# A change to a kernel

A Trainium2 kernel in raw Bass for eight cores. Each change is traced through the code before it is run; then its result is given, and at the end why.

## The inputs

From the reference program:

~~~python
kernel_name = 'mk_adj_resnorm_d1_adj_256_132656'
_drawn_inputs = setup_inputs
def setup_inputs(seed: int = 0):
    np.random.seed(seed)
    _w = jnp.asarray
    def _rec_inputs():
        import jax
        import jax.numpy as jnp
        _gk = jax.random.key(seed)
        x = -0.0005207 + 1.001 * jax.random.normal(jax.random.fold_in(_gk, 1), (8192, 256), jnp.float32)
        _w = (1.0 + jnp.arange(8192, dtype=jnp.float32)) ** -0.5
        _w = _w / _w.mean()
        _pij = jnp.clip(0.000488281 * _w[:, None] * _w[None, :], 0.0, 1.0)
        _a = jax.random.uniform(jax.random.fold_in(_gk, 2), (8192, 8192)) < _pij
        adj = _a.astype(jnp.int32)
        return x, adj
    x, adj = _rec_inputs()
    def _L0_gnn_setup():
        import jax, jax.numpy as jnp
        import numpy as np
        N, IN_DIM, OUT_DIM = (8192, 256, 256)
        NEG_INF = -1000000000.0
        key = jax.random.key(seed)
        k1, k2, k3, k4 = jax.random.split(key, 4)
        X = jax.random.normal(k1, (N, IN_DIM), dtype=jnp.float32)
        A = jax.random.randint(k2, (N, N), 0, 2).astype(jnp.int32)
        W_fc = jax.random.normal(k3, (IN_DIM, OUT_DIM), dtype=jnp.float32) * (1.0 / np.sqrt(IN_DIM))
        b_fc = jnp.zeros((OUT_DIM,), dtype=jnp.float32)
        w_att = jax.random.normal(k4, (2 * OUT_DIM,), dtype=jnp.float32) * (1.0 / np.sqrt(2 * OUT_DIM))
        b_att = jnp.zeros((), dtype=jnp.float32)
        return {'X': X, 'A': A, 'W_fc': W_fc, 'b_fc': b_fc, 'w_att': w_att, 'b_att': b_att}
    _L0_gnn_all = _L0_gnn_setup()
    _L0_gnn_in = {k: v for k, v in _L0_gnn_all.items() if k in ('W_fc', 'b_fc', 'w_att', 'b_att', )}
    del _L0_gnn_all
    return {
        "x": x,
        "adj": adj,
        "L0_gnn_W_fc": _L0_gnn_in["W_fc"],
        "L0_gnn_b_fc": _L0_gnn_in["b_fc"],
        "L0_gnn_w_att": _L0_gnn_in["w_att"],
        "L0_gnn_b_att": _L0_gnn_in["b_att"],
    }
def setup_inputs(seed=0):
    import zlib
    import numpy as np
    out = dict(_drawn_inputs(seed))
    spreads = {'L0_gnn_b_fc': (0.0, 0.1)}
    factors = {}
    for name, (base, spread) in spreads.items():
        noise = np.random.default_rng([zlib.crc32(name.encode()), seed]).standard_normal(out[name].shape)
        drawn = base * np.exp(spread * noise) if base else spread * noise
        out[name] = jnp.asarray(drawn.astype(out[name].dtype))
    for name, factor in factors.items():
        out[name] = (out[name] * factor).astype(out[name].dtype)
    return out
~~~

## The kernel

This version passes the check below. Parts that the changes do not touch are left out, as marked.

~~~python
from contextlib import ExitStack, contextmanager
from math import e as EULER, log
import numpy as np
import concourse.bass as bass
from concourse import mybir
F32 = mybir.dt.float32
F16 = mybir.dt.float16
BF16 = mybir.dt.bfloat16
I32 = mybir.dt.int32
ALU = mybir.AluOpType
ACT = mybir.ActivationFunctionType
AX = mybir.AxisListType
CORES = 8
P = 128
N = 8192
D = 256
KD = D // P
ATT = 2 * KD
WT_COLS = tuple(ATT + k * (D + 1) for k in range(KD + 1))
E1 = D + 1
GS = E1 + 1
ROWS = N // CORES
HALVES = 2
IT = ROWS // HALVES // P
RT = HALVES * IT
HW = IT * P
JT = 4
NB = N // P // JT
NT = NB * JT
CW = JT * HW
XW = JT * D
SIDE = 384
SEG_BLOCKS = (1, 1, 2, 3, 3, 3, 3)
SEGS = len(SEG_BLOCKS)
SEG_START = tuple(sum(SEG_BLOCKS[:s]) for s in range(SEGS + 1))
LAST_BLOCKS = 3
TRANSPOSE_STEP, PROJECT_STEP = 1, 3
RAW, MSK, GR = 5, 6, 4
CHUNKS = [(b, h) for b in range(NB - LAST_BLOCKS) for h in range(HALVES)]
CHUNKS += [(b, h) for h in range(HALVES) for b in range(NB - LAST_BLOCKS, NB)]
NCH = len(CHUNKS)
AT = {c: n for n, c in enumerate(CHUNKS)}
OPENED = {AT[(b, 0)]: b for b in range(NB)}
PARTS = 2
WARM_UP, WARM_ON, WARM_LAST = 23, 24, 24
SOURCE_SLOT, BIAS_SLOT, SUM_SLOT, FOLD_SLOT, GUARD_SLOT = 6, 19, 9, 25, 27
ROW_LOADS_AFTER = 15
CONSTANTS = 12
EPS = 1e-5
NEG_INF = -1.0e9
SCALE = 2.0 ** 10
TINY = 2.0 ** -60
RANGE_MAX, SCORE_MAX, W_MAX, VAR_MAX = 8.0, 1024.0, 2.0, 1.0e30
G_MAX, G_MIN, G_SRC, G_W, G_CONST, G_RANGE, G_ROWS = range(7)
GUARDS = G_ROWS + RT
def segment_of(b):
    return max(s for s in range(SEGS) if SEG_START[s] <= b)
def score_slot(q):
    s = segment_of(q)
    first, slots = AT[(SEG_START[s - 1], 0)], 2 * SEG_BLOCKS[s - 1]
    return first + max(0, slots - 3 - (SEG_START[s + 1] - 1 - q))
def top_slot(s):
    return score_slot(SEG_START[s + 1] - 1)
SPREAD_AT = (None, 1, 3, 6, 12, 18, 24)
SPREAD_BANK = (0, 0, 1, 4, 5, 6, 7)
SPREADS = {n: s for s, n in enumerate(SPREAD_AT) if s}
TOTAL_PIECES = ((6, 0, SIDE - E1), (7, SIDE - E1, 2 * (SIDE - E1)), (5, 2 * (SIDE - E1), D))
SCORED_IN = {n: [q for q in range(1, NB) if score_slot(q) == n] for n in range(NCH)}
TOP_STARTS = {top_slot(s): s for s in range(1, SEGS)}
def build(nc, x_nodes, adjT, WT, W_b, out):
    with ExitStack() as ctx:
        def sb(name, shape, dt=F32):
            return ctx.enter_context(nc.sbuf_tensor(name, shape, dt))
        def sem(name):
            return ctx.enter_context(nc.semaphore(name))
        x_all = sb("x_all", [P, NT, D])
        G = sb("G", [P, GR * JT, 2, GS], F16)
# ... lines 78 to 82 left out
        ZT = sb("ZT", [P, 2, D])
# ... lines 84 to 94 left out
        prior = sb("prior", [P, E1])
        s_dst = sb("s_dst", [P, NT])
        s_src = sb("s_src", [P, RT])
        e = sb("e", [P, NT])
        top_part = sb("top_part", [P, SEGS])
        top = sb("top", [P, SEGS])
        shift = sb("shift", [P, 1])
        above = sb("above", [P, NT])
        euler = sb("euler", [P, JT])
        top_drop = sb("top_drop", [P, SEGS])
        rescale = sb("rescale", [P, SEGS])
        guard = sb("guard", [P, G_ROWS])
        limit = sb("limit", [P, G_ROWS])
        within = sb("within", [P, GUARDS])
        held = sb("held", [P, 1])
        wtop = sb("wtop", [P, 4])
        flag = sb("flag", [P, 1], I32)
# ... lines 112 to 121 left out
        banks = ctx.enter_context(nc.psum_tensor("banks", [P, 8, 512], F32))
# ... lines 123 to 127 left out
        x_in = [sem(f"x_in{b}") for b in range(NB)]
# ... lines 129 to 131 left out
        score_set, src_set = sem("score_set"), sem("src_set")
        top_part_set, diag_set, top_mm, top_set = sem("top_part_set"), sem("diag_set"), sem("top_mm"), sem("top_set")
        shift_set, above_set, drop_set = sem("shift_set"), sem("above_set"), sem("drop_set")
        e_set, rescale_set = sem("e_set"), sem("rescale_set")
        den_hi_set, den_set, hi_set, g_set = sem("den_hi_set"), sem("den_set"), sem("hi_set"), sem("g_set")
        mask0_set, mask_set = sem("mask0_set"), sem("mask_set")
        mm_done, tile_done = sem("mm_done"), sem("tile_done")
        rescaled = [sem("rescaled0"), sem("rescaled1")]
        xsum_set, fold_set, prior_mm, prior_set = sem("xsum_set"), sem("fold_set"), sem("prior_mm"), sem("prior_set")
# ... lines 141 to 143 left out
            def __init__(self, path):
                self.zf_set, self.rden_set = sem(path + "_zf_set"), sem(path + "_rden_set")
                self.zt_mm, self.zt_set, self.y_mm = sem(path + "_zt_mm"), sem(path + "_zt_set"), sem(path + "_y_mm")
                self.y_set, self.stats_set, self.mv_set = sem(path + "_y_set"), sem(path + "_stats_set"), sem(path + "_mv_set")
                self.var_set, self.rstd_set, self.shift_set = sem(path + "_var_set"), sem(path + "_rstd_set"), sem(path + "_shift_set")
                self.out_dve, self.out_act = sem(path + "_out_dve"), sem(path + "_out_act")
        fast, slow = Finish("fast"), Finish("slow")
# ... lines 151 to 154 left out
        def mask_made(n, part=PARTS - 1):
            return mask_set, (n - 1) * PARTS + part + 1
        def raw_there(n):
            return raw_in[n % RAW], 16 * (n // RAW + (n % RAW > 0))
        def mask_part(part):
            return slice(part * CW // PARTS, (part + 1) * CW // PARTS)
        def bank(r):
            return banks[:, r, :]
        def side(r):
            return banks[:, r, SIDE:SIDE + P]
        def g_slot(b):
            return G[:, b % GR * JT:(b % GR + 1) * JT, :, :]
        def block_done(b):
            return AT[(b, 1)] + 1
# ... lines 169 to 175 left out
        def transpose_sums(pe, f, r):
            pe.wait_ge(f.zf_set, r + 1)
            for k in range(KD):
                last = nc.tensor.transpose(bank(r)[:, k * P:(k + 1) * P], Zf[:, r % IT, k * P:(k + 1) * P], ident[:, :])
            last.then_inc(f.zt_mm, 1)
        def transposed(act, f, r):
            act.wait_ge(f.zt_mm, r + 1)
            if r >= 2:
                act.wait_ge(f.y_mm, r - 1)
            nc.scalar.activation(ZT[:, r % 2, :], bank(r)[:, 0:D], ACT.Copy).then_inc(f.zt_set, 1)
        def y_bank(r):
            return bank(r)[:, D:2 * D]
        def project(pe, f, r):
            pe.wait_ge(f.zt_set, r + 1)
            for k in range(KD):
                last = nc.tensor.matmul(y_bank(r), ZT[:, r % 2, k * P:(k + 1) * P], Wsb[:, k, :], start=(k == 0), stop=(k == KD - 1))
            last.then_inc(f.y_mm, 1)
        def reciprocal(dve, f, r):
            dve.wait_ge(f.zf_set, r + 1)
            nc.vector.reciprocal(rden[:, r:r + 1], Zf[:, r % IT, D:E1]).then_inc(f.rden_set, 1)
        def residual(dve, f, r):
            dve.wait_ge(f.y_mm, r + 1)
            dve.wait_ge(f.rden_set, r + 1)
            nc.vector.scalar_tensor_tensor(out=y[:, r, :], in0=y_bank(r), scalar=rden[:, r:r + 1],
                                           in1=xb[:, r, :], op0=ALU.mult, op1=ALU.add).then_inc(f.y_set, 1)
        def moments(dve, f, r):
            dve.wait_ge(f.y_set, r + 1)
            nc.vector.bn_stats(stats[:, r, :], y[:, r, :]).then_inc(f.stats_set, 1)
        def deviation(dve, f, r):
            dve.wait_ge(f.stats_set, r + 1)
            nc.vector.bn_aggr(mv[:, r, :], stats[:, r, :]).then_inc(f.mv_set, 1)
        def end_of(dve, f, r):
            residual(dve, f, r)
            moments(dve, f, r)
            deviation(dve, f, r)
        def inverse_deviation(pool, f, r):
            pool.wait_ge(f.mv_set, r + 1)
            nc.gpsimd.tensor_scalar(var[:, r:r + 1], mv[:, r, 1:2], EPS, None, ALU.add).then_inc(f.var_set, 1)
            pool.wait_ge(f.var_set, r + 1)
            nc.gpsimd.tensor_tensor(rstd[:, r:r + 1], var[:, r:r + 1], mhalf[:, :], ALU.pow).then_inc(f.rstd_set, 1)
        def on_act(r):
            return IT <= r < RT - 1
        def mean_shift(pool, f, r):
            pool.wait_ge(f.rstd_set, r + 1)
            nc.gpsimd.tensor_scalar(shift_out[:, r:r + 1], mv[:, r, 0:1], rstd[:, r:r + 1], -1.0, ALU.mult, ALU.mult)\
              .then_inc(f.shift_set, 1)
        def normalise_act(act, f, r):
            act.wait_ge(f.shift_set, r - IT + 1)
            nc.scalar.activation(y[:, r, :], y[:, r, :], ACT.Identity, bias=shift_out[:, r:r + 1],
                                 scale=rstd[:, r:r + 1]).then_inc(f.out_act, 1)
        def normalise_dve(dve, f, r):
            dve.wait_ge(f.rstd_set, r + 1)
            nc.vector.tensor_scalar(y[:, r, :], y[:, r, :], mv[:, r, 0:1], rstd[:, r:r + 1],
                                    ALU.subtract, ALU.mult).then_inc(f.out_dve, 1)
        def store(sp, f, r0, r1, done):
            on_dve = sum(not on_act(r) for r in range(r1))
            if any(not on_act(r) for r in range(r0, r1)):
                sp.wait_ge(f.out_dve, on_dve)
            if r1 > on_dve and any(on_act(r) for r in range(r0, r1)):
                sp.wait_ge(f.out_act, r1 - on_dve)
            sp.dma_start(out[:, r0 * D:r1 * D], y[:, r0:r1, :].rearrange("p r d -> p (r d)")).then_inc(done, 16)
        block = ctx.enter_context(nc.Block())
        @contextmanager
        def general_path(engine, ahead, name):
            again = engine.value_load(flag[0:1, 0:1], min_val=0, max_val=1)
            engine.br_cond(again == 0, name, block.end_bb).branch_hint(ahead)
            with nc.body(name, valid_engines=[engine.engine]):
                yield
                engine.br(block.end_bb)
        @block.sync
        def _(sp):
            ahead = sp.mark_branch_hint_location()
            def load_nodes(q):
                sp.dma_start(x_all[:, q * JT:(q + 1) * JT, :], x_nodes[q].rearrange("p (t d) -> p t d", t=JT))\
                  .then_inc(x_in[q], 16)
            for k, (c0, c1) in enumerate(((0, WT_COLS[1]), (WT_COLS[1], WT_COLS[2]))):
                sp.dma_start(att_WT[:, c0:c1], WT[:, c0:c1]).then_inc(wt_in[k], 16)
            for n, (b, h) in enumerate(CHUNKS):
                if n:
                    for q in SCORED_IN[n]:
                        load_nodes(q)
                if n == RAW:
                    sp.wait_ge(mask0_set, JT)
                elif n > RAW:
                    sp.wait_ge(*mask_made(n - RAW))
                if n == 0:
                    for part in range(2):
                        at = slice(part * CW // 2, (part + 1) * CW // 2)
                        sp.dma_start(raw[:, 0, at], adjT[b, h, :, at]).then_inc(raw0_in[part], 16)
                    for q in SCORED_IN[0]:
                        load_nodes(q)
                else:
                    sp.dma_start(raw[:, n % RAW, :], adjT[b, h]).then_inc(raw_in[n % RAW], 16)
                if n == ROW_LOADS_AFTER:
                    sp.dma_start(row_consts[:, :], W_b).then_inc(consts_in, 16)
            store(sp, fast, 0, IT, stored)
            store(sp, fast, IT, RT - 2, stored)
            store(sp, fast, RT - 2, RT - 1, stored)
            store(sp, fast, RT - 1, RT, stored)
            sp.wait_ge(flag_set, 1)
            sp.wait_ge(stored, 16 * 4)
            with general_path(sp, ahead, "general_sp"):
                for h in range(HALVES):
                    for step in range(2 * NB):
                        n = 2 * NB * h + step
                        if n >= 2:
                            sp.wait_ge(gen_raw_used, n - 1)
                        sp.dma_start(raw[:, n % 2, :], adjT[step % NB, h]).then_inc(gen_raw_in[n % 2], 16)
                store(sp, slow, 0, RT, gen_stored)
                sp.wait_ge(gen_stored, 16)
        @block.gpsimd
        def _(pool):
            ahead = pool.mark_branch_hint_location()
            nc.gpsimd.memset(ones[:, :], 1.0).then_inc(const_set, 1)
            nc.gpsimd.memset(ident[:, :], 0.0).then_inc(const_set, 1)
            pool.wait_ge(const_set, 2)
            nc.gpsimd.affine_select(out=ident[:, :], in_=ident[:, :], compare_op=ALU.not_equal, fill=1.0,
                                    base=0, pattern=[[-1, P]], channel_multiplier=1).then_inc(ident_set, 1)
            nc.gpsimd.memset(step_bias[:, :], -100.0).then_inc(const_set, 1)
            nc.gpsimd.memset(euler[:, :], EULER).then_inc(const_set, 1)
            nc.gpsimd.memset(mhalf[:, :], -0.5).then_inc(const_set, 1)
            nc.gpsimd.memset(prior[:, D:E1], N * TINY).then_inc(const_set, 1)
            for column, bound in ((G_MAX, SCORE_MAX), (G_MIN, SCORE_MAX), (G_SRC, SCORE_MAX),
                                  (G_W, W_MAX), (G_CONST, SCORE_MAX), (G_RANGE, RANGE_MAX)):
                nc.gpsimd.memset(limit[:, column:column + 1], bound).then_inc(const_set, 1)
            pool.wait_ge(const_set, CONSTANTS)
            for s in range(1, SEGS):
                pool.wait_ge(drop_set, s)
                nc.gpsimd.tensor_tensor(rescale[:, s:s + 1], euler[:, 0:1], top_drop[:, s:s + 1], ALU.pow)\
                  .then_inc(rescale_set, 1)
                pool.wait_ge(above_set, s)
                for b in range(SEG_START[s], SEG_START[s + 1]):
                    of_block = slice(b * JT, (b + 1) * JT)
                    nc.gpsimd.tensor_tensor(e[:, of_block], euler[:, :], above[:, of_block], ALU.pow).then_inc(e_set, 1)
            for r in range(RT):
                inverse_deviation(pool, fast, r)
                if on_act(r):
                    mean_shift(pool, fast, r)
            pool.wait_ge(flag_set, 1)
            with general_path(pool, ahead, "general_pool"):
                for h in range(HALVES):
                    pool.wait_ge(gen_top_set, h + 1)
                    nc.gpsimd.partition_all_reduce(gen_peak, gen_top, P, bass.bass_isa.ReduceOp.max).then_inc(gen_max, 1)
                    for r in range(h * IT, (h + 1) * IT):
                        inverse_deviation(pool, slow, r)
# ... lines 321 to 323 left out
        def _(act):
            ahead = act.mark_branch_hint_location()
            def exponentials():
                act.wait_ge(shift_set, 1)
                nc.scalar.activation(e[:, 0:JT], s_dst[:, 0:JT], ACT.Exp, bias=shift[:, 0:1]).then_inc(e_set, 1)
            def high(b):
                act.wait_ge(x_in[b], 16)
                act.wait_ge(e_set, b + 1)
                if b >= GR:
                    act.wait_ge(mm_done, block_done(b - GR))
                for t in range(JT):
                    j = b * JT + t
                    nc.scalar.activation(g_slot(b)[:, t, 0, 0:D], x_all[:, j, :], ACT.Copy, scale=e[:, j:j + 1])\
                      .then_inc(hi_set, 1)
            def rescale_high(s):
                act.wait_ge(rescale_set, s)
                act.wait_ge(mm_done, block_done(SEG_START[s] - 1))
                for r in range(IT, RT):
                    nc.scalar.activation(bank(r)[:, 0:E1], bank(r)[:, 0:E1], ACT.Copy, scale=rescale[:, s:s + 1])\
                      .then_inc(rescaled[1], 1)
            def to_mask(n):
                act.wait_ge(*raw_there(n))
                if n >= MSK:
                    act.wait_ge(mm_done, n - MSK + 1)
                for part in range(PARTS):
                    at = mask_part(part)
                    nc.scalar.activation(mask[:, n % MSK, at], raw[:, n % RAW, at], ACT.Sigmoid, bias=step_bias[:, 0:1],
                                         scale=200.0).then_inc(mask_set, 1)
            act.dma_start(x_all[:, 0:JT, :], x_nodes[0].rearrange("p (t d) -> p t d", t=JT)).then_inc(x_in[0], 16)
            act.wait_ge(const_set, CONSTANTS)
            nc.scalar.activation(warm[:, :], step_bias[:, :], ACT.Exp)
            exponentials()
            high(0)
            for n, (b, h) in enumerate(CHUNKS):
                if n:
                    to_mask(n)
                if n in OPENED and b and b in SEG_START:
                    rescale_high(segment_of(b))
                if n + 1 in OPENED:
                    high(OPENED[n + 1])
                if n == NCH - 2:
                    for r in range(2):
                        transposed(act, fast, r)
            for r in range(2, RT):
                transposed(act, fast, r)
            for r in range(IT, RT - 1):
                normalise_act(act, fast, r)
            act.wait_ge(flag_set, 1)
            with general_path(act, ahead, "general_act"):
                for n in range(HALVES * NB):
                    act.wait_ge(gen_diff, n + 1)
                    if n:
                        act.wait_ge(gen_mm, n)
                    nc.scalar.activation(gen_probs, gen_diffs, ACT.Exp).then_inc(gen_p, 1)
                    if n % NB == NB - 1:
# ... lines 379 to 385 left out
        def _(dve):
            ahead = dve.mark_branch_hint_location()
            def scores(q):
                dve.wait_ge(x_in[q], 16)
                if q:
                    dve.wait_ge(wvec_set, 1)
# ... lines 392 to 401 left out
            def start_top(s):
                dve.wait_ge(score_set, SEG_START[s + 1] * JT)
                nc.vector.tensor_reduce(top_part[:, s:s + 1], s_dst[:, 0:SEG_START[s + 1] * JT], AX.X, ALU.max).then_inc(top_part_set, 1)
                dve.wait_ge(top_part_set, s + 1)
                if s:
                    dve.wait_ge(top_mm, s)
                else:
                    dve.wait_ge(ident_set, 1)
                nc.vector.tensor_scalar(diag[:, :], ident[:, :], top_part[:, s:s + 1], None, ALU.mult).then_inc(diag_set, 1)
            def finish_top(s):
                dve.wait_ge(top_mm, s + 1)
                nc.vector.tensor_reduce(top[:, s:s + 1], side(SPREAD_BANK[s]), AX.X, ALU.max).then_inc(top_set, 1)
                dve.wait_ge(top_set, s + 1)
                if s == 0:
                    nc.vector.tensor_scalar(shift[:, 0:1], top[:, 0:1], -1.0, log(SCALE), ALU.mult, ALU.add).then_inc(shift_set, 1)
                    return
                tiles = slice(SEG_START[s] * JT, SEG_START[s + 1] * JT)
                nc.vector.tensor_tensor(top_drop[:, s:s + 1], top[:, s - 1:s], top[:, s:s + 1], ALU.subtract).then_inc(drop_set, 1)
                nc.vector.tensor_scalar(above[:, tiles], s_dst[:, tiles], top[:, s:s + 1], log(SCALE), ALU.subtract, ALU.add)\
                  .then_inc(above_set, 1)
            def low(b):
                g, tiles = g_slot(b), slice(b * JT, (b + 1) * JT)
                dve.wait_ge(e_set, b + 1)
                if b >= GR:
                    dve.wait_ge(mm_done, block_done(b - GR))
                nc.vector.tensor_copy(g[:, :, 0, D], e[:, tiles]).then_inc(den_hi_set, 1)
                dve.wait_ge(den_hi_set, b + 1)
                nc.vector.tensor_tensor(g[:, :, 1, D], e[:, tiles], g[:, :, 0, D], ALU.subtract).then_inc(den_set, 1)
                for t in range(JT):
                    j = b * JT + t
                    dve.wait_ge(hi_set, j + 1)
                    nc.vector.scalar_tensor_tensor(out=g[:, t, 1, 0:D], in0=x_all[:, j, :], scalar=e[:, j:j + 1],
                                                   in1=g[:, t, 0, 0:D], op0=ALU.mult, op1=ALU.subtract).then_inc(g_set, 1)
            def rescale_low(s):
                dve.wait_ge(rescale_set, s)
                dve.wait_ge(mm_done, AT[(SEG_START[s] - 1, 0)] + 1)
                for r in range(IT):
                    nc.vector.tensor_scalar(bank(r)[:, 0:E1], bank(r)[:, 0:E1], rescale[:, s:s + 1], None, ALU.mult)\
                      .then_inc(rescaled[0], 1)
            def source_score(r):
                if r == 0:
                    dve.wait_ge(wvec_set, 2)
                if r >= 2:
                    dve.wait_ge(src_set, r - 1)
                nc.vector.tensor_tensor_reduce(out=junk_src[:, r % 2, :], in0=x_all[:, r, :], in1=ws[:, 0:D], scale=1.0,
                                               scalar=0.0, op0=ALU.mult, op1=ALU.add,
                                               accum_out=s_src[:, r:r + 1]).then_inc(src_set, 1)
            def add_block(q):
                if q == 1:
                    first = x_all[:, 0:JT, :]
                else:
                    dve.wait_ge(xsum_set, q - 1)
                    first = xsum[:, :, :]
                nc.vector.tensor_tensor(xsum[:, :, :], first, x_all[:, q * JT:(q + 1) * JT, :], ALU.add).then_inc(xsum_set, 1)
            def fold():
                dve.wait_ge(xsum_set, NB - 1)
                nc.vector.tensor_tensor(xsum[:, 0:2, :], xsum[:, 0:2, :], xsum[:, 2:4, :], ALU.add).then_inc(xsum_set, 1)
                dve.wait_ge(xsum_set, NB)
                nc.vector.tensor_tensor(xsum[:, 0, :], xsum[:, 0, :], xsum[:, 1, :], ALU.add).then_inc(fold_set, 1)
            def keep_prior():
                dve.wait_ge(prior_mm, 1)
                for r, c0, c1 in TOTAL_PIECES:
                    nc.vector.tensor_scalar(prior[:, c0:c1], bank(r)[:, E1:E1 + c1 - c0], TINY, None, ALU.mult).then_inc(prior_set, 1)
            def guard_parts():
                dve.wait_ge(top_set, SEGS)
                nc.vector.tensor_copy(guard[:, G_MAX:G_MAX + 1], top[:, SEGS - 1:SEGS]).then_inc(guard_set, 1)
                nc.vector.tensor_reduce(guard[:, G_MIN:G_MIN + 1], s_dst[:, :], AX.X, ALU.min, negate=True).then_inc(guard_set, 1)
                dve.wait_ge(src_set, RT)
                nc.vector.tensor_reduce(guard[:, G_SRC:G_SRC + 1], s_src[:, :], AX.X, ALU.max,
                                        apply_absolute_value=True).then_inc(guard_set, 1)
                dve.wait_ge(consts_in, 16)
                nc.vector.tensor_reduce(guard[:, G_W:G_W + 1], row_consts[:, 0:KD * D], AX.X,
                                        ALU.max, apply_absolute_value=True).then_inc(guard_set, 1)
                for c, value in enumerate((wd[:, D:D + 1], ws[:, D:D + 1], batt)):
                    nc.vector.tensor_copy(wtop[:, c:c + 1], value).then_inc(checked, 1)
                dve.wait_ge(checked, 3)
                nc.vector.tensor_reduce(guard[:, G_CONST:G_CONST + 1], wtop[:, 0:3], AX.X, ALU.max,
                                        apply_absolute_value=True).then_inc(guard_set, 1)
                dve.wait_ge(guard_set, 5)
                nc.vector.tensor_tensor(guard[:, G_RANGE:G_RANGE + 1], guard[:, G_MAX:G_MAX + 1], guard[:, G_MIN:G_MIN + 1],
                                        ALU.add).then_inc(guard_set, 1)
                dve.wait_ge(guard_set, 6)
                nc.vector.tensor_tensor(within[:, 0:G_ROWS], guard[:, 0:G_ROWS], limit[:, 0:G_ROWS], ALU.is_le).then_inc(checked, 1)
            def rows_held():
                dve.wait_ge(fast.mv_set, RT)
                nc.vector.tensor_scalar(within[:, G_ROWS:GUARDS], mv[:, :, 1], VAR_MAX, None, ALU.is_le).then_inc(checked, 1)
                dve.wait_ge(checked, 5)
                nc.vector.tensor_reduce(held[:, :], within[:, :], AX.X, ALU.min).then_inc(held_set, 1)
            def raise_flag():
                dve.wait_ge(held_mm, 1)
                nc.vector.tensor_scalar(flag[:, :], bank(0)[:, 0:1], P - 0.5, None, ALU.is_ge).then_inc(flag_set, 1)
            def sums(r):
                dve.wait_ge(tile_done, r + 1)
                if r >= IT:
                    dve.wait_ge(fast.zt_mm, r - IT + 1)
                    dve.wait_ge(fast.rden_set, r - IT + 1)
                nc.vector.tensor_tensor(Zf[:, r % IT, 0:E1], prior[:, :], bank(r)[:, 0:E1], ALU.add).then_inc(fast.zf_set, 1)
# ... lines 499 to 514 left out
            for n, (b, h) in enumerate(CHUNKS):
# ... lines 516 to 530 left out
                if 0 <= n - BIAS_SLOT < RT:
                    r = n - BIAS_SLOT
                    nc.vector.tensor_tensor(xb[:, r, :], x_all[:, r, :], bx, ALU.add).then_inc(xb_set, 1)
                if 1 <= n - SUM_SLOT < NB:
                    add_block(n - SUM_SLOT)
                if n == GUARD_SLOT:
                    guard_parts()
                if n == FOLD_SLOT:
                    fold()
                if n == FOLD_SLOT + 2:
                    keep_prior()
            dve.wait_ge(prior_set, len(TOTAL_PIECES))
            dve.wait_ge(const_set, CONSTANTS)
            for r in range(IT):
                sums(r)
                reciprocal(dve, fast, r)
            dve.wait_ge(xb_set, RT)
            for r in range(IT):
                end_of(dve, fast, r)
                if r:
                    normalise_dve(dve, fast, r - 1)
            for r in range(IT, RT):
                sums(r)
                reciprocal(dve, fast, r)
                if r == IT:
                    normalise_dve(dve, fast, IT - 1)
                if r >= IT + 2:
                    end_of(dve, fast, r - 2)
            end_of(dve, fast, RT - 2)
            end_of(dve, fast, RT - 1)
            rows_held()
            normalise_dve(dve, fast, RT - 1)
            raise_flag()
            dve.wait_ge(flag_set, 1)
            with general_path(dve, ahead, "general_dve"):
                done = [0]
                def step(instruction):
                    done[0] += 1
                    instruction.then_inc(gen_step, 1)
                    dve.wait_ge(gen_step, done[0])
                def tile(ap, t):
                    return ap[:, t * HW:(t + 1) * HW]
                step(nc.vector.tensor_scalar(s_src[:, :], s_src[:, :], ws[:, D:D + 1], None, ALU.add))
                step(nc.vector.tensor_scalar(s_dst[:, :], s_dst[:, :], wd[:, D:D + 1], None, ALU.add))
                for h in range(HALVES):
# ... lines 576 to 610 left out
                    for r in range(h * IT, (h + 1) * IT):
                        step(nc.vector.tensor_copy(Zf[:, r % IT, 0:D], bank(r % IT)[:, 0:D]))
                        nc.vector.tensor_copy(Zf[:, r % IT, D:E1], bank(IT + r % IT)[:, 0:1]).then_inc(slow.zf_set, 1)
                        reciprocal(dve, slow, r)
                    for r in range(h * IT, (h + 1) * IT):
# ... lines 616 to 619 left out
        def _(pe):
            ahead = pe.mark_branch_hint_location()
            def warm_up(count):
                for _ in range(count):
                    nc.tensor.matmul(bank(5)[:, 0:P], warm16[:, :], warm16[:, :], start=True, stop=True)
            def broadcast_top(s):
                pe.wait_ge(diag_set, s + 1)
                nc.tensor.matmul(side(SPREAD_BANK[s]), ones[:, :], diag[:, :], start=(s == 0), stop=True, skip_group_check=True).then_inc(top_mm, 1)
            def total_nodes():
                pe.wait_ge(fold_set, 1)
                pe.wait_ge(rescaled[1], IT * (SEGS - 1))
                for r, c0, c1 in TOTAL_PIECES:
                    last = nc.tensor.matmul(bank(r)[:, E1:E1 + c1 - c0], ones[:, :], xsum[:, 0, c0:c1], start=False, stop=True, skip_group_check=True)
                last.then_inc(prior_mm, 1)
# ... lines 634 to 648 left out
            def products(n):
                b, h = CHUNKS[n]
                s = segment_of(b)
                opens, last_block = b == SEG_START[s], b == NB - 1
                if n == 1:
                    pe.wait_ge(wvec_set, 2)
                if n - 1 in SPREADS:
                    pe.wait_ge(top_set, SPREADS[n - 1] + 1)
                if n == AT[(NB - LAST_BLOCKS, HALVES - 1)]:
                    pe.wait_ge(prior_set, len(TOTAL_PIECES))
                if h == 0:
                    pe.wait_ge(den_set, b + 1)
                pairs = [(t, i) for t in range(JT) for i in range(IT)]
                if last_block:
                    half = JT // 2
                    pairs = [(t, i) for t in range(half) for i in range(IT)] + [(t, i) for i in range(IT) for t in range(half, JT)]
                for t, i in pairs:
                    if h == 0 and (i == 0 or last_block):
                        pe.wait_ge(g_set, b * JT + t + 1)
                    if i == 0 and t % (JT // PARTS) == 0:
                        pe.wait_ge(*mask_made(n, t * PARTS // JT))
                    if opens and s and t == 0:
                        pe.wait_ge(rescaled[h], IT * (s - 1) + i + 1)
                    for part in range(2):
                        last = product(n, t, i, part)
                    if last_block and t == JT - 1:
                        last.then_inc(tile_done, 1)
                        if h == HALVES - 1:
                            between_tiles(i)
                    if n >= NCH - LAST_BLOCKS and i == IT - 1 and not last_block:
                        between_chunks(JT * (n - (NCH - LAST_BLOCKS)) + t)
                if not last_block:
                    last.then_inc(mm_done, 1)
            def between_chunks(step):
                if step == 0:
                    pe.wait_ge(consts_in, 16)
                if 0 <= step - PROJECT_STEP < IT:
                    project(pe, fast, step - PROJECT_STEP)
                if 0 <= step - TRANSPOSE_STEP < IT:
                    transpose_sums(pe, fast, step - TRANSPOSE_STEP)
            def between_tiles(i):
                if i >= 1:
                    transpose_sums(pe, fast, IT + i - 1)
                if i >= 2:
                    project(pe, fast, IT + i - 2)
# ... lines 694 to 707 left out
            for n in range(1, NCH):
                if n in SPREADS:
                    broadcast_top(SPREADS[n])
                if n == FOLD_SLOT + 2:
                    total_nodes()
                products(n)
            transpose_sums(pe, fast, RT - 1)
            for r in range(RT - 2, RT):
                project(pe, fast, r)
            pe.wait_ge(held_set, 1)
            nc.tensor.matmul(bank(0)[:, 0:1], ones[:, :], held[:, :], start=True, stop=True).then_inc(held_mm, 1)
            pe.wait_ge(flag_set, 1)
            with general_path(pe, ahead, "general_pe"):
                for h in range(HALVES):
                    pe.wait_ge(gen_diag_set, h + 1)
                    if h:
                        pe.wait_ge(slow.y_set, IT)
                    nc.tensor.matmul(bank(7), ones[:, :], gen_diag, start=True, stop=True).then_inc(gen_src_mm, 1)
                    for b in range(NB):
                        n = NB * h + b
# ... lines 728 to 742 left out
def kernel(**inputs):
# ... lines 744 to 747 left out
    W = np.ascontiguousarray(inputs["L0_gnn_W_fc"])
    b_fc = np.asarray(inputs["L0_gnn_b_fc"])
    w_att = np.asarray(inputs["L0_gnn_w_att"])
    WT = np.concatenate([W.T.reshape(KD, P, D), b_fc.reshape(KD, P, 1)], axis=2)
# ... lines 752 to 770 left out
    args = [nc.dram_tensor(f"in_{k}", per_core[0][k].shape, mybir.dt.from_np(per_core[0][k].dtype),
                           kind="ExternalInput").ap() for k in names]
    out = nc.dram_tensor("out", (P, RT * D), F32, kind="ExternalOutput").ap()
# ... lines 774 to 778 left out
~~~

## The check

Each version is built for the chip and then run in the instruction-level simulator with its race detector on. The run must end, and the outputs must be finite and agree with the reference within bounds. A version can fail by a data race, a semaphore race, a deadlock, NaN or inf, wrong values, a read of memory that it has not written, or a refusal by the build. The simulator fills memory that was never written with NaN and refuses most reads of bytes that still belong to an earlier tile.

## Change 1, to the kernel above

~~~diff
--- before.py
+++ after.py
@@ -30,10 +30,10 @@
 CW = JT * HW
 XW = JT * D
 SIDE = 384
-SEG_BLOCKS = (1, 1, 2, 3, 3, 3, 3)
+SEG_BLOCKS = (1, 1, 2, 3, 3, 2, 2, 2)
 SEGS = len(SEG_BLOCKS)
 SEG_START = tuple(sum(SEG_BLOCKS[:s]) for s in range(SEGS + 1))
-LAST_BLOCKS = 3
+LAST_BLOCKS = 2
 TRANSPOSE_STEP, PROJECT_STEP = 1, 3
 RAW, MSK, GR = 5, 6, 4
 CHUNKS = [(b, h) for b in range(NB - LAST_BLOCKS) for h in range(HALVES)]
@@ -41,10 +41,12 @@
 NCH = len(CHUNKS)
 AT = {c: n for n, c in enumerate(CHUNKS)}
 OPENED = {AT[(b, 0)]: b for b in range(NB)}
+SECOND_OPENED = {AT[(SEG_START[s], 1)]: s for s in range(1, SEGS)}
 PARTS = 2
 WARM_UP, WARM_ON, WARM_LAST = 23, 24, 24
-SOURCE_SLOT, BIAS_SLOT, SUM_SLOT, FOLD_SLOT, GUARD_SLOT = 6, 19, 9, 25, 27
-ROW_LOADS_AFTER = 15
+SOURCE_SLOT, BIAS_SLOT, FOLD_SLOT, TOTAL_SLOT, GUARD_SLOT = 6, 12, 26, 28, 29
+ADD_AT = (None,) + tuple(min(q + 8, 20) for q in range(1, 11)) + (20, 22, 23, 26, 26)
+ROW_LOADS_AFTER = 6
 CONSTANTS = 12
 EPS = 1e-5
 NEG_INF = -1.0e9
@@ -55,18 +57,15 @@
 GUARDS = G_ROWS + RT
 def segment_of(b):
     return max(s for s in range(SEGS) if SEG_START[s] <= b)
-def score_slot(q):
-    s = segment_of(q)
-    first, slots = AT[(SEG_START[s - 1], 0)], 2 * SEG_BLOCKS[s - 1]
-    return first + max(0, slots - 3 - (SEG_START[s + 1] - 1 - q))
-def top_slot(s):
-    return score_slot(SEG_START[s + 1] - 1)
-SPREAD_AT = (None, 1, 3, 6, 12, 18, 24)
-SPREAD_BANK = (0, 0, 1, 4, 5, 6, 7)
+SCORE_AT = (None, 0, 2, 2, 4, 4, 5, 9, 10, 11, 16, 17, 19, 20, 24, 25)
+LOAD_AT = SCORE_AT[:NB - 2] + (25, 26)
+SPREAD_AT = (None, 1, 3, 6, 12, 18, 21, 26)
+SPREAD_BANK = (0, 0, 1, 4, 5, 6, 3, 7)
 SPREADS = {n: s for s, n in enumerate(SPREAD_AT) if s}
-TOTAL_PIECES = ((6, 0, SIDE - E1), (7, SIDE - E1, 2 * (SIDE - E1)), (5, 2 * (SIDE - E1), D))
-SCORED_IN = {n: [q for q in range(1, NB) if score_slot(q) == n] for n in range(NCH)}
-TOP_STARTS = {top_slot(s): s for s in range(1, SEGS)}
+TOTAL_PIECES = ((4, 0, SIDE - E1), (5, SIDE - E1, 2 * (SIDE - E1)), (6, 2 * (SIDE - E1), D))
+SCORED_IN = {n: [q for q in range(1, NB) if SCORE_AT[q] == n] for n in range(NCH)}
+LOADED_AT = {n: [q for q in range(1, NB) if LOAD_AT[q] == n] for n in range(NCH)}
+TOP_STARTS = {SCORE_AT[SEG_START[s + 1] - 1]: s for s in range(1, SEGS)}
 def build(nc, x_nodes, adjT, WT, W_b, out):
     with ExitStack() as ctx:
         def sb(name, shape, dt=F32):
@@ -95,14 +94,12 @@
         prior = sb("prior", [P, E1])
         s_dst = sb("s_dst", [P, NT])
         s_src = sb("s_src", [P, RT])
-        e = sb("e", [P, NT])
+        e = sb("e", [P, NT + SEGS - 1])
         top_part = sb("top_part", [P, SEGS])
         top = sb("top", [P, SEGS])
         shift = sb("shift", [P, 1])
-        above = sb("above", [P, NT])
-        euler = sb("euler", [P, JT])
-        top_drop = sb("top_drop", [P, SEGS])
-        rescale = sb("rescale", [P, SEGS])
+        above = sb("above", [P, NT + SEGS - 1])
+        euler = sb("euler", [P, JT + 1])
         guard = sb("guard", [P, G_ROWS])
         limit = sb("limit", [P, G_ROWS])
         within = sb("within", [P, GUARDS])
@@ -132,7 +129,7 @@
         score_set, src_set = sem("score_set"), sem("src_set")
         top_part_set, diag_set, top_mm, top_set = sem("top_part_set"), sem("diag_set"), sem("top_mm"), sem("top_set")
         shift_set, above_set, drop_set = sem("shift_set"), sem("above_set"), sem("drop_set")
-        e_set, rescale_set = sem("e_set"), sem("rescale_set")
+        e_set = sem("e_set")
         den_hi_set, den_set, hi_set, g_set = sem("den_hi_set"), sem("den_set"), sem("hi_set"), sem("g_set")
         mask0_set, mask_set = sem("mask0_set"), sem("mask_set")
         mm_done, tile_done = sem("mm_done"), sem("tile_done")
@@ -162,6 +159,12 @@
             return banks[:, r, :]
         def side(r):
             return banks[:, r, SIDE:SIDE + P]
+        def e_cols(b):
+            first = b * JT + segment_of(b)
+            return slice(first, first + JT)
+        def rescale(s):
+            first = e_cols(SEG_START[s]).start - 1
+            return slice(first, first + 1)
         def g_slot(b):
             return G[:, b % GR * JT:(b % GR + 1) * JT, :, :]
         def block_done(b):
@@ -214,7 +217,7 @@
             pool.wait_ge(f.var_set, r + 1)
             nc.gpsimd.tensor_tensor(rstd[:, r:r + 1], var[:, r:r + 1], mhalf[:, :], ALU.pow).then_inc(f.rstd_set, 1)
         def on_act(r):
-            return IT <= r < RT - 1
+            return IT <= r < RT - 2
         def mean_shift(pool, f, r):
             pool.wait_ge(f.rstd_set, r + 1)
             nc.gpsimd.tensor_scalar(shift_out[:, r:r + 1], mv[:, r, 0:1], rstd[:, r:r + 1], -1.0, ALU.mult, ALU.mult)\
@@ -236,8 +239,7 @@
             sp.dma_start(out[:, r0 * D:r1 * D], y[:, r0:r1, :].rearrange("p r d -> p (r d)")).then_inc(done, 16)
         block = ctx.enter_context(nc.Block())
         @contextmanager
-        def general_path(engine, ahead, name):
-            again = engine.value_load(flag[0:1, 0:1], min_val=0, max_val=1)
+        def general_path(engine, ahead, name, again):
             engine.br_cond(again == 0, name, block.end_bb).branch_hint(ahead)
             with nc.body(name, valid_engines=[engine.engine]):
                 yield
@@ -250,9 +252,10 @@
                   .then_inc(x_in[q], 16)
             for k, (c0, c1) in enumerate(((0, WT_COLS[1]), (WT_COLS[1], WT_COLS[2]))):
                 sp.dma_start(att_WT[:, c0:c1], WT[:, c0:c1]).then_inc(wt_in[k], 16)
+            load_nodes(0)
             for n, (b, h) in enumerate(CHUNKS):
                 if n:
-                    for q in SCORED_IN[n]:
+                    for q in LOADED_AT[n]:
                         load_nodes(q)
                 if n == RAW:
                     sp.wait_ge(mask0_set, JT)
@@ -262,7 +265,7 @@
                     for part in range(2):
                         at = slice(part * CW // 2, (part + 1) * CW // 2)
                         sp.dma_start(raw[:, 0, at], adjT[b, h, :, at]).then_inc(raw0_in[part], 16)
-                    for q in SCORED_IN[0]:
+                    for q in LOADED_AT[0]:
                         load_nodes(q)
                 else:
                     sp.dma_start(raw[:, n % RAW, :], adjT[b, h]).then_inc(raw_in[n % RAW], 16)
@@ -273,8 +276,9 @@
             store(sp, fast, RT - 2, RT - 1, stored)
             store(sp, fast, RT - 1, RT, stored)
             sp.wait_ge(flag_set, 1)
+            again = sp.value_load(flag[0:1, 0:1], min_val=0, max_val=1)
             sp.wait_ge(stored, 16 * 4)
-            with general_path(sp, ahead, "general_sp"):
+            with general_path(sp, ahead, "general_sp", again):
                 for h in range(HALVES):
                     for step in range(2 * NB):
                         n = 2 * NB * h + step
@@ -301,18 +305,18 @@
             pool.wait_ge(const_set, CONSTANTS)
             for s in range(1, SEGS):
                 pool.wait_ge(drop_set, s)
-                nc.gpsimd.tensor_tensor(rescale[:, s:s + 1], euler[:, 0:1], top_drop[:, s:s + 1], ALU.pow)\
-                  .then_inc(rescale_set, 1)
                 pool.wait_ge(above_set, s)
                 for b in range(SEG_START[s], SEG_START[s + 1]):
-                    of_block = slice(b * JT, (b + 1) * JT)
-                    nc.gpsimd.tensor_tensor(e[:, of_block], euler[:, :], above[:, of_block], ALU.pow).then_inc(e_set, 1)
+                    with_factor = b == SEG_START[s]
+                    cols = slice(e_cols(b).start - with_factor, e_cols(b).stop)
+                    nc.gpsimd.tensor_tensor(e[:, cols], euler[:, 0:JT + with_factor], above[:, cols], ALU.pow).then_inc(e_set, 1)
             for r in range(RT):
                 inverse_deviation(pool, fast, r)
                 if on_act(r):
                     mean_shift(pool, fast, r)
             pool.wait_ge(flag_set, 1)
-            with general_path(pool, ahead, "general_pool"):
+            again = pool.value_load(flag[0:1, 0:1], min_val=0, max_val=1)
+            with general_path(pool, ahead, "general_pool", again):
                 for h in range(HALVES):
                     pool.wait_ge(gen_top_set, h + 1)
                     nc.gpsimd.partition_all_reduce(gen_peak, gen_top, P, bass.bass_isa.ReduceOp.max).then_inc(gen_max, 1)
@@ -332,14 +336,16 @@
                 if b >= GR:
                     act.wait_ge(mm_done, block_done(b - GR))
                 for t in range(JT):
-                    j = b * JT + t
-                    nc.scalar.activation(g_slot(b)[:, t, 0, 0:D], x_all[:, j, :], ACT.Copy, scale=e[:, j:j + 1])\
+                    at = e_cols(b).start + t
+                    nc.scalar.activation(g_slot(b)[:, t, 0, 0:D], x_all[:, b * JT + t, :], ACT.Copy, scale=e[:, at:at + 1])\
                       .then_inc(hi_set, 1)
             def rescale_high(s):
-                act.wait_ge(rescale_set, s)
+                act.wait_ge(e_set, SEG_START[s] + 1)
                 act.wait_ge(mm_done, block_done(SEG_START[s] - 1))
+                if s == SEGS - 1:
+                    act.wait_ge(prior_set, len(TOTAL_PIECES))
                 for r in range(IT, RT):
-                    nc.scalar.activation(bank(r)[:, 0:E1], bank(r)[:, 0:E1], ACT.Copy, scale=rescale[:, s:s + 1])\
+                    nc.scalar.activation(bank(r)[:, 0:E1], bank(r)[:, 0:E1], ACT.Copy, scale=e[:, rescale(s)])\
                       .then_inc(rescaled[1], 1)
             def to_mask(n):
                 act.wait_ge(*raw_there(n))
@@ -349,7 +355,6 @@
                     at = mask_part(part)
                     nc.scalar.activation(mask[:, n % MSK, at], raw[:, n % RAW, at], ACT.Sigmoid, bias=step_bias[:, 0:1],
                                          scale=200.0).then_inc(mask_set, 1)
-            act.dma_start(x_all[:, 0:JT, :], x_nodes[0].rearrange("p (t d) -> p t d", t=JT)).then_inc(x_in[0], 16)
             act.wait_ge(const_set, CONSTANTS)
             nc.scalar.activation(warm[:, :], step_bias[:, :], ACT.Exp)
             exponentials()
@@ -357,8 +362,8 @@
             for n, (b, h) in enumerate(CHUNKS):
                 if n:
                     to_mask(n)
-                if n in OPENED and b and b in SEG_START:
-                    rescale_high(segment_of(b))
+                if n + 1 in SECOND_OPENED:
+                    rescale_high(SECOND_OPENED[n + 1])
                 if n + 1 in OPENED:
                     high(OPENED[n + 1])
                 if n == NCH - 2:
@@ -366,10 +371,12 @@
                         transposed(act, fast, r)
             for r in range(2, RT):
                 transposed(act, fast, r)
-            for r in range(IT, RT - 1):
-                normalise_act(act, fast, r)
+            for r in range(IT, RT):
+                if on_act(r):
+                    normalise_act(act, fast, r)
             act.wait_ge(flag_set, 1)
-            with general_path(act, ahead, "general_act"):
+            again = act.value_load(flag[0:1, 0:1], min_val=0, max_val=1)
+            with general_path(act, ahead, "general_act", again):
                 for n in range(HALVES * NB):
                     act.wait_ge(gen_diff, n + 1)
                     if n:
@@ -416,27 +423,28 @@
                     nc.vector.tensor_scalar(shift[:, 0:1], top[:, 0:1], -1.0, log(SCALE), ALU.mult, ALU.add).then_inc(shift_set, 1)
                     return
                 tiles = slice(SEG_START[s] * JT, SEG_START[s + 1] * JT)
-                nc.vector.tensor_tensor(top_drop[:, s:s + 1], top[:, s - 1:s], top[:, s:s + 1], ALU.subtract).then_inc(drop_set, 1)
-                nc.vector.tensor_scalar(above[:, tiles], s_dst[:, tiles], top[:, s:s + 1], log(SCALE), ALU.subtract, ALU.add)\
+                weights = slice(e_cols(SEG_START[s]).start, e_cols(SEG_START[s + 1] - 1).stop)
+                nc.vector.tensor_tensor(above[:, rescale(s)], top[:, s - 1:s], top[:, s:s + 1], ALU.subtract).then_inc(drop_set, 1)
+                nc.vector.tensor_scalar(above[:, weights], s_dst[:, tiles], top[:, s:s + 1], log(SCALE), ALU.subtract, ALU.add)\
                   .then_inc(above_set, 1)
             def low(b):
-                g, tiles = g_slot(b), slice(b * JT, (b + 1) * JT)
+                g = g_slot(b)
                 dve.wait_ge(e_set, b + 1)
                 if b >= GR:
                     dve.wait_ge(mm_done, block_done(b - GR))
-                nc.vector.tensor_copy(g[:, :, 0, D], e[:, tiles]).then_inc(den_hi_set, 1)
+                nc.vector.tensor_copy(g[:, :, 0, D], e[:, e_cols(b)]).then_inc(den_hi_set, 1)
                 dve.wait_ge(den_hi_set, b + 1)
-                nc.vector.tensor_tensor(g[:, :, 1, D], e[:, tiles], g[:, :, 0, D], ALU.subtract).then_inc(den_set, 1)
+                nc.vector.tensor_tensor(g[:, :, 1, D], e[:, e_cols(b)], g[:, :, 0, D], ALU.subtract).then_inc(den_set, 1)
                 for t in range(JT):
-                    j = b * JT + t
+                    j, at = b * JT + t, e_cols(b).start + t
                     dve.wait_ge(hi_set, j + 1)
-                    nc.vector.scalar_tensor_tensor(out=g[:, t, 1, 0:D], in0=x_all[:, j, :], scalar=e[:, j:j + 1],
+                    nc.vector.scalar_tensor_tensor(out=g[:, t, 1, 0:D], in0=x_all[:, j, :], scalar=e[:, at:at + 1],
                                                    in1=g[:, t, 0, 0:D], op0=ALU.mult, op1=ALU.subtract).then_inc(g_set, 1)
             def rescale_low(s):
-                dve.wait_ge(rescale_set, s)
+                dve.wait_ge(e_set, SEG_START[s] + 1)
                 dve.wait_ge(mm_done, AT[(SEG_START[s] - 1, 0)] + 1)
                 for r in range(IT):
-                    nc.vector.tensor_scalar(bank(r)[:, 0:E1], bank(r)[:, 0:E1], rescale[:, s:s + 1], None, ALU.mult)\
+                    nc.vector.tensor_scalar(bank(r)[:, 0:E1], bank(r)[:, 0:E1], e[:, rescale(s)], None, ALU.mult)\
                       .then_inc(rescaled[0], 1)
             def source_score(r):
                 if r == 0:
@@ -531,21 +539,22 @@
                 if 0 <= n - BIAS_SLOT < RT:
                     r = n - BIAS_SLOT
                     nc.vector.tensor_tensor(xb[:, r, :], x_all[:, r, :], bx, ALU.add).then_inc(xb_set, 1)
-                if 1 <= n - SUM_SLOT < NB:
-                    add_block(n - SUM_SLOT)
+                for q in range(1, NB):
+                    if ADD_AT[q] == n:
+                        add_block(q)
+                if n == FOLD_SLOT:
+                    fold()
+                if n == TOTAL_SLOT:
+                    keep_prior()
                 if n == GUARD_SLOT:
                     guard_parts()
-                if n == FOLD_SLOT:
-                    fold()
-                if n == FOLD_SLOT + 2:
-                    keep_prior()
             dve.wait_ge(prior_set, len(TOTAL_PIECES))
             dve.wait_ge(const_set, CONSTANTS)
             for r in range(IT):
                 sums(r)
                 reciprocal(dve, fast, r)
             dve.wait_ge(xb_set, RT)
-            for r in range(IT):
+            for r in range(IT - 1):
                 end_of(dve, fast, r)
                 if r:
                     normalise_dve(dve, fast, r - 1)
@@ -553,16 +562,21 @@
                 sums(r)
                 reciprocal(dve, fast, r)
                 if r == IT:
+                    end_of(dve, fast, IT - 1)
+                    normalise_dve(dve, fast, IT - 2)
+                elif r == IT + 1:
                     normalise_dve(dve, fast, IT - 1)
-                if r >= IT + 2:
+                else:
                     end_of(dve, fast, r - 2)
             end_of(dve, fast, RT - 2)
             end_of(dve, fast, RT - 1)
+            normalise_dve(dve, fast, RT - 2)
             rows_held()
             normalise_dve(dve, fast, RT - 1)
             raise_flag()
             dve.wait_ge(flag_set, 1)
-            with general_path(dve, ahead, "general_dve"):
+            again = dve.value_load(flag[0:1, 0:1], min_val=0, max_val=1)
+            with general_path(dve, ahead, "general_dve", again):
                 done = [0]
                 def step(instruction):
                     done[0] += 1
@@ -627,7 +641,7 @@
                 nc.tensor.matmul(side(SPREAD_BANK[s]), ones[:, :], diag[:, :], start=(s == 0), stop=True, skip_group_check=True).then_inc(top_mm, 1)
             def total_nodes():
                 pe.wait_ge(fold_set, 1)
-                pe.wait_ge(rescaled[1], IT * (SEGS - 1))
+                pe.wait_ge(rescaled[1], IT * (SEGS - 2))
                 for r, c0, c1 in TOTAL_PIECES:
                     last = nc.tensor.matmul(bank(r)[:, E1:E1 + c1 - c0], ones[:, :], xsum[:, 0, c0:c1], start=False, stop=True, skip_group_check=True)
                 last.then_inc(prior_mm, 1)
@@ -675,18 +689,20 @@
                         last.then_inc(tile_done, 1)
                         if h == HALVES - 1:
                             between_tiles(i)
-                    if n >= NCH - LAST_BLOCKS and i == IT - 1 and not last_block:
-                        between_chunks(JT * (n - (NCH - LAST_BLOCKS)) + t)
+                    if n >= NCH - LAST_BLOCKS and i == IT - 1 and t < JT // (1 + last_block):
+                        between_steps(JT * (n - (NCH - LAST_BLOCKS)) + t)
                 if not last_block:
                     last.then_inc(mm_done, 1)
-            def between_chunks(step):
+            def between_steps(step):
                 if step == 0:
                     pe.wait_ge(consts_in, 16)
-                if 0 <= step - PROJECT_STEP < IT:
-                    project(pe, fast, step - PROJECT_STEP)
                 if 0 <= step - TRANSPOSE_STEP < IT:
                     transpose_sums(pe, fast, step - TRANSPOSE_STEP)
+                if 0 <= step - PROJECT_STEP < IT - 1:
+                    project(pe, fast, step - PROJECT_STEP)
             def between_tiles(i):
+                if i == 0:
+                    project(pe, fast, IT - 1)
                 if i >= 1:
                     transpose_sums(pe, fast, IT + i - 1)
                 if i >= 2:
@@ -708,7 +724,7 @@
             for n in range(1, NCH):
                 if n in SPREADS:
                     broadcast_top(SPREADS[n])
-                if n == FOLD_SLOT + 2:
+                if n == TOTAL_SLOT:
                     total_nodes()
                 products(n)
             transpose_sums(pe, fast, RT - 1)
@@ -717,7 +733,8 @@
             pe.wait_ge(held_set, 1)
             nc.tensor.matmul(bank(0)[:, 0:1], ones[:, :], held[:, :], start=True, stop=True).then_inc(held_mm, 1)
             pe.wait_ge(flag_set, 1)
-            with general_path(pe, ahead, "general_pe"):
+            again = pe.value_load(flag[0:1, 0:1], min_val=0, max_val=1)
+            with general_path(pe, ahead, "general_pe", again):
                 for h in range(HALVES):
                     pe.wait_ge(gen_diag_set, h + 1)
                     if h:
~~~

### Trace

1. Hunks in order.
- Constants: `SEG_BLOCKS` has eight segments (SEG_START 0,1,2,4,7,10,12,14,16) and `LAST_BLOCKS` is 2. `SECOND_OPENED`, `ADD_AT`, `SCORE_AT`, `LOAD_AT`, `LOADED_AT`, `TOTAL_SLOT` are new. Slots move; `SPREAD_BANK` gains bank 3; `TOTAL_PIECES` goes to banks 4, 5, 6.
- Buffers: `e` and `above` are 71 wide, `euler` 5; `top_drop`, the `rescale` tensor and `rescale_set` go. Helpers `e_cols` and `rescale` are added.
- `on_act` is rows 4, 5. `general_path` takes `again`; each engine loads it itself.
- SP: block 0's load comes from ACT; loads follow `LOADED_AT`.
- Pool: factor and first block share one pow.
- ACT: `high` and `rescale_high` reindexed; the last rescale waits on `prior_set`.
- DVE: `finish_top`, `low`, `rescale_low` reindexed; adds, fold, tail reordered.
- PE: `total_nodes` waits for less; `between_steps` and `between_tiles` reordered.

2. Chunk order. NB=16, NCH=32: n=2b+h for b<14, then (14,0)=28, (15,0)=29, (14,1)=30, (15,1)=31. `mm_done` reaches 29 after n=28 and 30 after n=30. Largest waits: `block_done(13)`=28, `to_mask(31)` 26, `high(15)` 24, `rescale_low(7)` 27. Each is met by a chunk no later than n=27, so the counts still name the intended chunks.

3. Do the new `e` columns overlap? `e_cols(0)`=0:4, `rescale(1)`=4:5, `e_cols(1)`=5:9, `rescale(2)`=9:10, `e_cols(15)`=67:71; the width is 64+7=71. In `finish_top(7)`, weights are 63:71 and tiles 56:64, eight each. Column 62 gets the drop. Pool waits `drop_set` s and `above_set` s, then reads five columns of `above` and `euler[:, 0:5]`, which the memset of `euler[:, :]` fills. Every byte is written before it is read.

4. Does `e_set` >= `SEG_START[s] + 1` cover the factor? There is still one increment per block, and the factor is written by the instruction for block SEG_START[s]. For s=7 that is increment 15. Pool gives these in ascending order behind successive drop waits, so the former `rescale_set` wait is covered.

5. Score schedule. `scores(q)` runs at 0,2,2,4,4,5,9,10,11,16,17,19,20,24,25; `TOP_STARTS` is 0:1, 2:2, 5:3, 11:4, 17:5, 20:6, 25:7; spreads are one chunk later each. The dispatch lines in the DVE loop, and the body of `scores`, are left out. Do late loads block? Block 15's load is issued at SP n=26, behind `mask_made(20)`; the DVE needs it at n=25. Mask 20 needs `mm_done` 15 and ACT's earlier `high(10)` with e_set 11, from the spread at 18. None needs DVE n=25, so no cycle.

6. Spread banks. s=6 goes to bank 3 before n=21, whose products use banks 4–7; s=7 goes to bank 7 before n=26, whose products use 0–3. The next chunk waits `top_set` 7 or 8, so PE does not return to the bank under the DVE read. Could ACT touch bank 7 then? `rescale_high(6)` is finished before products(25) go through (rescaled[1] 21..24), and `rescale_high(7)` needs e_set 15, behind that top. With start=False, would bank 3 accumulate? Each bank that is used hosts one spread, except bank 0, whose s=1 spread repeats the passing arrangement. The opening start flag is in `product`, left out; per the Trainium skill's PSUM page, such a flag clears bits across the bank, leaving columns 384:512 to be overwritten.

7. Totals. Pieces use columns 257:384, 257:384, 257:259 of banks 4, 5, 6, beside the sums and the spreads. `total_nodes` precedes products(28) and waits `IT * (SEGS - 2)`=24, that is rescales 1..6. Rescale 7 also writes banks 4–7 from ACT: does it collide with the total matmuls or with the DVE reads in `keep_prior`? ACT waits `prior_set` 3, which follows all three reads. PE returns to banks 4–7 only at n=30, where `prior_set` 3 is awaited as well. The same-bank pairs are ordered.

8. Can that new wait deadlock? `rescale_high(7)` runs at ACT n=29 (AT[(14,1)]=30). `high(14)` and `high(15)` are issued at ACT n=27 and 28, ahead of it, as are masks up to 29. `keep_prior` at DVE n=28 needs `prior_mm`, which needs `fold_set` from n=26 and rescaled[1] 24. Fold needs xsum 15: `ADD_AT` places adds 14 and 15 at n=26, ahead of the fold in program order, after scores at 24 and 25. No link leads back to ACT n=29.

9. Tail on PE. n=30: step 1 transpose 0, step 2 transpose 1, step 3 transpose 2 then project 0. ACT at n=30 makes mask 30, then transposed 0 and 1 (zt_mm 1, 2), then mask 31. n=31: `t < JT // (1 + last_block)` gives t=0,1: step 4 transpose 3 and project 1, step 5 project 2. `transposed(2)` needs y_mm 1 (step 3); `transposed(3)` needs y_mm 2 (step 4). `between_tiles(0)` runs project 3; later tiles give transposes 4,5,6 and projects 4,5. Every wait has its producer ahead.

10. Tail on DVE. sums 0–3 need `tile_done` 1–4, from n=29. end_of 0–2 need y_mm 3 (step 5). Then sums(4) at tile_done 5, then end_of(3) on y_mm 4: PE reaches project 3 without needing zf_set 5, which comes at `between_tiles(1)`. sums(6) needs zt_mm 3; end_of(4) needs y_mm 5, issued after transpose 5, whose zf_set 6 was given at r=5. end_of(5) needs y_mm 6 after transpose 6 with zf_set 7. No cycle. Zf reuse is held by zt_mm and rden_set.

11. Stores. Normalise order on DVE is 0,1,2,3,6,7; ACT does 4,5. Store 0:4 waits out_dve 4; 4:6 waits out_act 2; 6:7 waits out_dve 5; 7:8 waits out_dve 6. shift_set gives 1, 2 for rows 4, 5. Each count names its row.

12. Bias rows. `xb` starts at n=12 and row constants load at SP n=6. Does a wait cover `bx`? `guard_parts` waits `consts_in` only at n=29, but it also came after the bias in the old slots (27 against 19). Where `bx` lies, and any wait for it, are in left-out lines; no fault follows from the printed ones. x_all rows 0–7 lie in blocks 0, 1, scored at the start.

13. Smaller points. `x_in[0]` is still raised once, by SP. Each `value_load` follows `flag_set` 1; SP holds the value across `stored`. The general path is taken only when the flag is 0; the inputs stay within the limits. `guard_parts` reads `top[:, 7]` after top_set 8.

14. Forecast. The riskiest new access is ACT's rescale of banks 4–6 near the totals, closed by `act.wait_ge(prior_set, len(TOTAL_PIECES))`. No printed line gives a fault; the remaining doubt is the left-out DVE dispatch and `product`. The version is expected to pass.

Verdict before the run: it passes the check (chance of passing: 85 in 100).

### Result

The version passed the check. It also gave the right result on a Trainium2 chip.

## Why change 1 passed

A near version failed with a data race:

~~~text
PsumBankConflict: PSUM bank conflict (core 0): PE WRITE(banks) and the earlier Activation WRITE(banks) both use PSUM bank 4, partitions 0-31, and nothing orders them: the earlier instruction is Activation instruction #149 and engine PE is only synchronized with Activation instructions through #146.
Prior Instruction I-684 : ACT Activation wait:S[mm_done]>=28 out=[dt.float32@banks_set+2048:[[4096, 128], [1, 257]]] in=[dt.float32@banks_set+2048:[[4096, 128], [1, 257]], 0, dt.float32@e_set+62:[[71, 128], [1, 1]], 0] func=ActivationFunctionType.Copy  update:S[rescaled1]++1
[cut]
~~~

From that version to this one:

~~~diff
--- before.py
+++ after.py
@@ -45,6 +45,6 @@
 PARTS = 2
 WARM_UP, WARM_ON, WARM_LAST = 23, 24, 24
-SOURCE_SLOT, BIAS_SLOT, FOLD_SLOT, GUARD_SLOT = 6, 12, 28, 29
-ADD_AT = (None,) + tuple(min(q + 8, 20) for q in range(1, 11)) + (20, 22, 23, 27, 28)
+SOURCE_SLOT, BIAS_SLOT, FOLD_SLOT, TOTAL_SLOT, GUARD_SLOT = 6, 12, 26, 28, 29
+ADD_AT = (None,) + tuple(min(q + 8, 20) for q in range(1, 11)) + (20, 22, 23, 26, 26)
 ROW_LOADS_AFTER = 6
 CONSTANTS = 12
@@ -343,4 +343,6 @@
                 act.wait_ge(e_set, SEG_START[s] + 1)
                 act.wait_ge(mm_done, block_done(SEG_START[s] - 1))
+                if s == SEGS - 1:
+                    act.wait_ge(prior_set, len(TOTAL_PIECES))
                 for r in range(IT, RT):
                     nc.scalar.activation(bank(r)[:, 0:E1], bank(r)[:, 0:E1], ACT.Copy, scale=e[:, rescale(s)])\
@@ -543,5 +545,5 @@
                 if n == FOLD_SLOT:
                     fold()
-                if n == FOLD_SLOT + 1:
+                if n == TOTAL_SLOT:
                     keep_prior()
                 if n == GUARD_SLOT:
@@ -723,5 +725,5 @@
                 if n in SPREADS:
                     broadcast_top(SPREADS[n])
-                if n == FOLD_SLOT + 1:
+                if n == TOTAL_SLOT:
                     total_nodes()
                 products(n)
~~~

The place most exposed is bank 4, with banks 5 and 6. `TOTAL_PIECES` puts the node-total matmuls there, while ACT's last rescale rewrites columns `0:E1` of banks 4 to 7. `total_nodes` waits only for `IT * (SEGS - 2)` = 24 rescale counts, rescales 1 to 6, so it does not order rescale 7.

`act.wait_ge(prior_set, len(TOTAL_PIECES))` supplies that order: the total matmuls, then the three reads in `keep_prior`, then the rescale. It does not deadlock the queues, because fold is at n=26, the totals run at n=28 and ACT issues this rescale at n=29.

The near version lacked the wait and placed the totals at `FOLD_SLOT + 1` = 29. Its message shows the pair: an Activation waiting `mm_done` >= 28, which is `block_done(13)`; its output at 2048, which is bank 4 (4 × 512); its scale at `e` + 62, which is `rescale(7)`. The other side is an unordered PE write to bank 4. It is the first total matmul: chunk 29 works on banks 0 to 3, and `products` waits on `rescaled[1]` and on mask 30 before chunk 30 writes bank 4.

The deciding rule, from the PSUM skill page and the message, is that two engines on one bank and quadrant need an order even at disjoint columns.

The trace in hindsight. The forecast was right, and by the right cause. Step 7 decided it: it asked about rescale 7 against the totals and closed it with the `prior_set` wait; step 8 closed the possible deadlock that this wait brings. Recounted, no wait or order that the trace relies on is false. Step 1's "`total_nodes` waits for less" is wrong as a count: the wait is 24 before (`IT * 6`) and after, but with an eighth segment 24 no longer covers the last rescale.

Step 12 (`bx`), step 6 (`product`'s start flag) and step 5 (the DVE dispatch and `scores`) rested on left-out lines; step 13's "the inputs stay within the limits" was a guess. The pass, in the simulator and on the chip, settles the doubts about `bx`, the start flag and the late loads for this run. Whether the general path ran is not shown.

To carry over. When a change leaves the count that a PE write waits for short of the last increment, list the later reads and writes by other engines in the same PSUM banks, disjoint columns included. Find the wait that orders each, then check that this wait cannot hold back its own producer.
